# A change to a kernel

A Trainium2 kernel in raw Bass. Each change is traced through the code before it is run; then its result is given, and at the end why.

## The kernel

This version passes the check below. Parts that the changes do not touch are left out, as marked.

~~~python
import concourse.bass as bass
# ... lines 2 to 9 stand in the diff
    B, T, E = out.shape
    TT = T // P
    NT = B * TT
    GP = 16
    C0, C1, C2 = (a.shape[1] // B for a in (x0, x1, x2))
    T1, T2 = idx1.shape[0] // GP, idx2.shape[0] // GP
    EM = w0t.shape[1]
# ... lines 17 to 23 stand in the diff
    TOPK = 2
    NTILE = TOPK * NT + NE - 1
    ROW = E + 2
    ID, GATE = E, E + 1
    EPS = 1e-5
# ... lines 29 to 34 stand in the diff
        def sb(name, shape, dt=fp32):
            return ctx.enter_context(nc.sbuf_tensor(name, shape, dt))
        def ps(name, shape):
            return ctx.enter_context(nc.psum_tensor(name, shape, fp32))
# ... lines 39 to 61 stand in the diff
        lng_b = sb("lng_b", [P, E])
# ... lines 63 to 70 stand in the diff
            def part(shape, dt=fp32):
# ... lines 72 to 77 stand in the diff
                if dt != fp32:
                    a = a.bitcast(dt)
                names = "abcd"[:len(shape) - 1]
                if len(shape) == 2:
                    return a
# ... lines 83 to 98 stand in the diff
        st1 = sb("st1", [P, TT, 6])
        mv1 = sb("mv1", [P, TT, 2])
        rs1 = sb("rs1", [P, TT])
# ... lines 102 to 113 stand in the diff
        onT = sb("onT", [KH, 2 * T])
# ... lines 115 to 132 left out
        iota = sb("iota", [P, NTILE])
# ... lines 134 to 164 left out
        BK = ps("BK", [P, 8, 512])
        S, ST, M0, M1 = BK[:, 0:HU, :], BK[:, HU:2 * HU, :], BK[:, 6, :], BK[:, 7, :]
        H = [BK[:, 2 * p:2 * p + 2, :].rearrange("p b n -> p (b n)")[:, 0:FF] for p in range(2)]
# ... lines 168 to 195 stand in the diff
        def moe_loads(sp):
            sp.wait_ge(s["r_tab"], 1)
            sp.wait_ge(s["sc2"], 16 * NT)
            sp.wait_ge(s["sc1"], 16 * NT)
# ... lines 200 to 288 left out
        def moe_vector(dve):
            done = [0]
# ... lines 291 to 378 left out
        def moe_gpsimd(pool):
# ... lines 380 to 382 left out
            pool.wait_ge(s["pool_r"], B)
# ... lines 384 to 386 left out
            pool.wait_ge(s["r_gate2"], 1)
# ... lines 388 to 394 stand in the diff
                pool.wait_ge(s["m_y"], t + 1)
                pool.wait_ge(s[f"m_meta{p}"], 16 * k + 16)
                wait_prev(pool, s["m_add"], 16 * t)
                nc.gpsimd.tensor_tensor(yg8[p][:, :], ysum[p][:, :], meta[p][:, 1:2].to_broadcast([P, E]),
                                        ALU.mult).then_inc(s["m_yg"], 1)
# ... lines 400 to 410 left out
            with pool.Fori(1, NTILE // 2) as k:
                add(2 * k, k, 0)
                add(2 * k + 1, k, 1)
            add(NTILE - 1, NTILE // 2, 0, more=False)
# ... lines 415 to 430 stand in the diff
                (lnb_b[:, :], ln_b.partition_broadcast(P)),
            ]
# ... lines 433 to 466 stand in the diff
                last.then_inc(s["pe_xT"], 1)
# ... lines 468 to 474 stand in the diff
                    last = nc.tensor.matmul(M0[0:T2, EM:2 * EM], x12T[:, at + c * T2:at + (c + 1) * T2],
# ... lines 476 to 486 stand in the diff
                for c in range(TT):
                    o = M0[:, c * E:(c + 1) * E]
                    nc.tensor.matmul(o, y01[:, c * P:(c + 1) * P], wfa[:, :], start=True, stop=False)
                    last = nc.tensor.matmul(o, y2[:, c * P:(c + 1) * P], wfb[:, :], start=False, stop=True)
                last.then_inc(s["pe_h"], 1)
            def f_x1T(n):
                pe.wait_ge(s["dve_x1"], n + 1)
                for c in range(2):
                    for t in range(TT):
# ... lines 496 to 552 stand in the diff
                    pe.wait_ge(s["dve_v"], i + 1)
                pe.wait_ge(s["act_exp"], U * i + u + 1)
# ... lines 555 to 560 left out
            def b_oT(j, t):
                if t == 0:
                    pe.wait_ge(s["act_oT"], U * j + U)
                else:
                    pe.wait_ge(s["dve_on"], TT * j + t)
                for u in range(U):
                    last = transpose(M1[:, u * HU * 32:(u + 1) * HU * 32], oT[:, u, t * P:(t + 1) * P], HU * 32)
                last.then_inc(s["pe_oT"], 1)
            def b_onT(j):
                pe.wait_ge(s["dve_on"], TT * j + TT)
                for c in range(2):
                    for t in range(TT):
                        f = on[:, t, :, :].rearrange("p h d -> p (h d)")
                        last = transpose(M1[0:KH, (c * TT + t) * P:(c * TT + t + 1) * P],
                                         f[:, c * KH:(c + 1) * KH], P)
                last.then_inc(s["pe_onT"], 1)
            def b_y(j):
# ... lines 578 to 584 left out
            def b_x2T(j):
                pe.wait_ge(s["dve_x2"], j + 1)
                for c in range(2):
                    for t in range(TT):
                        last = transpose(M1[0:KH, (c * TT + t) * P:(c * TT + t + 1) * P],
                                         x2c[:, t, c * KH:(c + 1) * KH], P)
                last.then_inc(s["pe_x2T"], 1)
            def b_lg(j):
                pe.wait_ge(s["act_x2T"], j + 1)
# ... lines 594 to 597 left out
                                                start=(c == 0), stop=(c == 1))
# ... lines 599 to 676 stand in the diff
        def _(act):
            act.wait_ge(s["ld_const"], n_const)
# ... lines 679 to 690 stand in the diff
                wait_prev(act, s["pe_h"], n)
                nc.scalar.activation(y01[:, :], M0[:, 0:T], ACT.Identity, bias=bias01[:, :])
                nc.scalar.activation(y2[0:EM, :], M0[0:EM, T:2 * T], ACT.Identity, bias=bias2[:, :]) \
                    .then_inc(s["act_y"], 1)
            def f_x1T(n):
                act.wait_ge(s["pe_x1T"], n + 1)
# ... lines 697 to 714 stand in the diff
                nc.scalar.activation(pT[u % 2][:, :, :], ST[:, :, :], ACT.Exp).then_inc(s["act_exp"], 1)
            def a_oT(i, u):
                act.wait_ge(s["pe_pv"], U * i + u + 1)
                if u == 0:
                    wait_prev(act, s["pe_oT"], TT * i)
                nc.scalar.activation(oT[:, u, :], M1[0:HU * 32, 0:T], ACT.Copy).then_inc(s["act_oT"], 1)
            def b_onT(j):
                act.wait_ge(s["pe_onT"], j + 1)
                wait_prev(act, s["pe_yat"], j)
                nc.scalar.activation(onT[:, :], M1[0:KH, :], ACT.Copy).then_inc(s["act_onT"], 1)
            def b_x2T(j):
                act.wait_ge(s["pe_x2T"], j + 1)
                wait_prev(act, s["pe_lg"], j)
                nc.scalar.activation(x2T[:, :], M1[0:KH, :], ACT.Copy).then_inc(s["act_x2T"], 1)
            def step(i, p, tok, att, clo):
# ... lines 730 to 774 stand in the diff
                last.then_inc(done_st, 1)
                apart(dve)
# ... lines 777 to 785 left out
            def f_h(n):
                dve.wait_ge(s["pe_h"], n + 1)
                dst = hr[:, ds(TT * n, TT), :]
# ... lines 789 to 791 left out
                dve.wait_ge(s["dve_h"], n + 1)
# ... lines 793 to 795 left out
            def f_x1(n):
                dve.wait_ge(s["pool_rs1"], n + 1)
# ... lines 798 to 808 stand in the diff
                nc.vector.tensor_copy(v[p][:, :, :, 0:HD],
                                      M0[:, 0:TT * E].rearrange("p (t h d) -> p t h d", t=TT, d=HD)) \
# ... lines 811 to 827 stand in the diff
                    wait_prev(dve, s["pe_onT"], j)
                m = M1[:, 0:HEADS * 32].rearrange("p (h d) -> p h d", d=32)
                nc.vector.reciprocal(rden[:, t, :], m[:, :, HD]).then_inc(s["dve_rden"], 1)
                dve.wait_ge(s["dve_rden"], TT * j + t + 1)
# ... lines 832 to 834 left out
            def b_yb(j):
# ... lines 836 to 858 left out
            def b_lg(j):
                dve.wait_ge(s["pe_lg"], j + 1)
                nc.vector.tensor_copy(lg[:, ds(TT * j, TT), :], M1[:, 0:TT * NE].rearrange("p (t e) -> p t e", e=NE)) \
# ... lines 862 to 899 stand in the diff
        def _(pool):
# ... lines 901 to 905 left out
                .then_inc(s["pool_init"], 1)
# ... lines 907 to 915 stand in the diff
                                             bass.IndirectOffsetOnAxis(i1[:, g:g + 1], 0)).then_inc(s["ga1"], 16)
            pool.wait_ge(s["ld_idx0"], 16)
            for c in range(TT):
                for g in range(GP):
# ... lines 920 to 930 stand in the diff
                    .then_inc(s["pool_xs"], 1)
            def rsqrt(rs, mv, var, ready, free, added, done, n):
                pool.wait_ge(ready, n + 1)
                wait_prev(pool, free, n)
# ... lines 935 to 944 stand in the diff
                    rsqrt(rs1, mv1, var1, s["dve_mv1"], s["dve_x1"], s["pool_var1"], s["pool_rs1"], n)
                if clo:
                    hj = hr[:, ds(TT * j, TT), :]
                    pool.wait_ge(s["dve_yn"], j + 1)
                    nc.gpsimd.tensor_tensor(yg[:, :, :], yn[:, :, :], lng_b[:, :].unsqueeze(1).to_broadcast([P, TT, E]),
                                            ALU.mult).then_inc(s["pool_ln"], 1)
                    pool.wait_ge(s["pool_ln"], 2 * j + 1)
                    nc.gpsimd.tensor_tensor(yl[:, :, :], yg[:, :, :], lnb_b[:, :].unsqueeze(1).to_broadcast([P, TT, E]),
# ... lines 953 to 960 stand in the diff
            over_images(pool, step)
# ... lines 962 to 973 left out
def kernel(**inputs):
# ... lines 975 to 980 left out
    B, C, H, _ = x.shape
    T, P = 256, 128
# ... lines 983 to 987 left out
    arrays = {
# ... lines 989 to 995 left out
        "ew1": a["L0_ffn_W1"], "eb1": a["L0_ffn_b1"], "ew2": a["L0_ffn_W2"], "eb2": a["L0_ffn_b2"],
# ... lines 997 to 1003 stand in the diff
    nc = bacc.Bacc("TRN2", target_bir_lowering=False, num_devices=1)
# ... lines 1005 to 1010 left out
~~~

## The check

Each version is built for the chip and then run in the instruction-level simulator with its race detector on. The run must end, and the outputs must be finite and agree with the reference within bounds. A version can fail by a data race, a semaphore race, a deadlock, NaN or inf, wrong values, a read of memory that it has not written, or a refusal by the build. The simulator fills memory that was never written with NaN and refuses most reads of bytes that still belong to an earlier tile.

## Change 1, to the kernel above

~~~diff
--- before.py
+++ after.py
@@ -2,8 +2,8 @@
 from concourse import mybir
 from contextlib import ExitStack
 def vit_tower(nc, x0, x1, x2, w0t, w1t, w2t, b012, wft, bf, idx0, idx1, idx2, w_qkv, w_out, b_out, ln_g, ln_b,
-              wrt, ew1, eb1, ew2, eb2, c_ident, c_tri, c_interp1, c_interp2, c_kone, c_iota, out):
-    fp32, i32 = mybir.dt.float32, mybir.dt.int32
+              wrt, ew1, eb1, ew2, eb2, c_ident, c_tri, c_interp1, c_interp2, c_iota, out):
+    fp32, bf16, i32 = mybir.dt.float32, mybir.dt.bfloat16, mybir.dt.int32
     ALU, ACT, AX = mybir.AluOpType, mybir.ActivationFunctionType, mybir.AxisListType
     ds = bass.ds
     P = 128
@@ -17,7 +17,11 @@
     KH = E // 2
     HD, HEADS = 16, E // 16
     U, HU = 4, HEADS // 4
-    G = HEADS // 4
+    HH = HEADS // 2
+    NPART = 3
+    QPART, KPART = (0, 0, 1, 1, 0, 2), (0, 1, 0, 1, 2, 0)
+    KS = len(QPART) * HD
+    KM = KS + NPART
     NX1, NX2 = GP * C1 // KH, GP * C2 // KH
     NE, DM, FF = ew1.shape
     FC = FF // P
@@ -29,6 +33,8 @@
     SCALE = 1.0 / HD ** 0.5
     HILO = 512 // P
     xs_d = nc.dram_tensor("slot_rows", (NTILE * P, ROW), fp32).ap()
+    g2_d = nc.dram_tensor("level2_patches", (idx2.shape[0], x2.shape[1]), fp32).ap()
+    qk_d = nc.dram_tensor("qk_parts", (2, 2, NPART, E, T), bf16).ap()
     acc_d = nc.dram_tensor("acc_rows", (NT * P + P, E), fp32).ap()
     ctx = ExitStack()
     with ctx:
@@ -39,23 +45,22 @@
         def sem(name):
             return ctx.enter_context(nc.semaphore(name))
         ident = sb("ident", [P, P])
+        ident16 = sb("ident16", [P, P], bf16)
         tri = sb("tri", [P, P])
         ones = sb("ones", [P, P])
-        kone = sb("kone", [P, 1])
         mhalf = sb("mhalf", [P, TT])
         epsc = sb("epsc", [P, TT])
-        m1c = sb("m1c", [T1, T])
-        m2c = sb("m2c", [T2, T])
-        w0s = sb("w0s", [GP * C0, EM])
+        bd = sb("bd", [P, P])
+        rr = sb("rr", [P, T])
+        bd2 = sb("bd2", [P, EM])
+        rr2 = sb("rr2", [P, T])
         w1s = sb("w1s", [KH, NX1, EM])
         w2s = sb("w2s", [KH, NX2, EM])
         bias01 = sb("bias01", [P, 1])
         bias2 = sb("bias2", [EM, 1])
         wfa = sb("wfa", [P, E])
         wfb = sb("wfb", [EM + 1, E])
-        wq = sb("wq", [KH, 2, G * P])
-        wk = sb("wk", [KH, 2, G * P])
-        wv = sb("wv", [KH, 2, E])
+        wqkv = sb("wqkv", [KH, 2, 3 * E])
         wo = sb("wo", [KH, 2, E])
         wr = sb("wr", [KH, 2, NE])
         bout_b = sb("bout_b", [P, E])
@@ -63,8 +68,11 @@
         lnb_b = sb("lnb_b", [P, E])
         i0 = sb("i0", [P, TT, GP], i32)
         i1 = sb("i1", [T1, GP], i32)
-        i2 = sb("i2", [T2, GP], i32)
-        n_shared = GP * B * (C2 + C1 + TT * C0)
+        i2 = sb("i2", [P, T2 * GP // P], i32)
+        g1 = sb("g1", [T1, GP, B * C1])
+        g0 = sb("g0", [P, TT, GP, B * C0])
+        g2 = sb("g2", [P, T2 * GP // P, B * C2])
+        n_shared = 17000
         shared = sb("shared", [P, n_shared])
         def carve():
             at = [0]
@@ -72,6 +80,8 @@
                 n = 1
                 for d in shape[1:]:
                     n *= d
+                if dt == bf16:
+                    n //= 2
                 a = shared[0:shape[0], at[0]:at[0] + n]
                 at[0] += n
                 assert at[0] <= n_shared
@@ -83,16 +93,10 @@
                 return a.rearrange(f"p ({' '.join(names)}) -> p {' '.join(names)}",
                                    **dict(zip(names[1:], shape[2:])))
             return part
-        early = carve()
-        g2 = early([T2, GP, B * C2])
-        g1 = early([T1, GP, B * C1])
-        g0 = early([P, TT, GP, B * C0])
         xs0 = sb("xs0", [P, TT, GP, C0])
         xs1 = sb("xs1", [T1, GP, C1])
-        xs2 = sb("xs2", [T2, GP, C2])
-        x0T = sb("x0T", [GP * C0, T])
+        xs2 = [sb(f"xs2{p}", [T2, GP, C2]) for p in range(2)]
         x12T = sb("x12T", [KH, NX1 * T1 + NX2 * T2])
-        o12 = sb("o12", [T1, 2 * EM])
         y01 = sb("y01", [P, T])
         y2 = sb("y2", [EM + 1, T])
         hr = sb("hr", [P, NT, E])
@@ -102,12 +106,17 @@
         var1 = sb("var1", [P, TT])
         xn1 = sb("xn1", [P, TT, E])
         x1T = sb("x1T", [KH, 2, T])
-        qT = [sb(f"qT{p}", [P, G, T]) for p in range(2)]
-        kT = [sb(f"kT{p}", [P, G, T]) for p in range(2)]
+        early = carve()
+        qk = early([KH, 2, NPART, 2, T], bf16)
+        qkr = [early([KH, 2 * T]) for which in range(2)]
+        qs = [early([KM, HEADS, T], bf16) for p in range(2)]
+        ks = [early([KM, HEADS, T], bf16) for p in range(2)]
         v = [sb(f"v{p}", [P, TT, HEADS, 2 * HD]) for p in range(2)]
-        negmax = sb("negmax", [P, TT, HEADS, 32])
-        qa = sb("qa", [P, G, T])
-        pT = [sb(f"pT{p}", [P, HU, 2 * T]) for p in range(2)]
+        negmax = sb("negmax", [P, TT, HEADS])
+        nmr = sb("nmr", [P, 2, TT, HH])
+        nm = sb("nm", [P, 2, TT, NPART, HH], bf16)
+        nmT = sb("nmT", [NPART * HH, 2, T], bf16)
+        pT = [early([P, HU, 2 * T]) for p in range(2)]
         oT = sb("oT", [HU * 32, U, T])
         rden = sb("rden", [P, TT, HEADS])
         on = sb("on", [P, TT, HEADS, HD])
@@ -168,28 +177,35 @@
         XT = [BK[:, 4 + p, :] for p in range(2)]
         Y = [BK[:, 6 + p, 0:E] for p in range(2)]
         names = ("ld_const ld_idx0 ld_idx1 ld_idx2 ga0 ga1 ga2 ld_w dve_init pool_init pool_zero ld_pad pool_xs "
-                 "pe_xT pe_o12 pe_y pe_h pe_x1T pe_q01 pe_q2k0 pe_k12 pe_v pe_s pe_nmT pe_st pe_pv "
-                 "pe_oT pe_onT pe_yat pe_x2T pe_lg act_xT act_o12 act_y act_x1T act_q01 act_q2k0 act_exp "
-                 "act_oT act_onT act_x2T dve_max dve_qa dve_on dve_rden dve_h dve_st1 dve_mv1 dve_x1 dve_k12 dve_v "
+                 "pe_xT pe_o12 pe_y pe_h pe_x1T pe_q pe_k pe_v pe_s pe_nmT pe_st pe_pv "
+                 "pe_oT pe_onT pe_yat pe_x2T pe_lg act_xT act_o12 act_y act_x1T act_q act_k act_nmT act_exp "
+                 "act_oT act_onT act_x2T dve_max dve_nmp dve_nm dve_on dve_rden dve_h dve_st1 dve_mv1 dve_x1 dve_q dve_k dve_q3 dve_k3 pool_q pool_k dve_v "
                  "dve_yb dve_st2 dve_mv2 dve_yn dve_st3 dve_mv3 dve_x2 dve_lg pool_rs1 pool_rs2 pool_rs3 "
-                 "pool_var1 pool_var2 pool_var3 pool_ln pool_h2 pool_r st_acc "
+                 "ld_xs20 ld_xs21 st_g2 st_qk0 st_qk1 ld_qk0 ld_qk1 ld_mx0 ld_mx1 pool_var1 pool_var2 pool_var3 pool_ln pool_h2 pool_r st_acc "
                  "r_dve r_ls r_exp r_cnt pe_rank pe_tot r_slot r_gate1 r_gate2 r_tab sc1 sc2 "
                  "m_x0 m_x1 m_wa0 m_wa1 m_wb0 m_wb1 m_b0 m_b1 m_tr m_xT m_s1 m_gelu m_s2 m_y m_yg m_add m_meta0 m_meta1 out_done").split()
         s = {n: sem(n) for n in names}
-        n_const = 20 * 16
+        N_QK = 16 * 2 * len(QPART)
+        n_const = 16 * 16
         block = ctx.enter_context(nc.Block())
         def over_images(eng, step):
             step(-1, 1, True, False, False)
             step(0, 0, True, True, False)
             step(1, 1, True, True, True)
             step(2, 0, True, True, True)
-            with eng.Fori(1, (B - 2) // 2) as k:
+            with eng.Fori(1, B // 2 - 2) as k:
                 step(2 * k + 1, 1, True, True, True)
                 step(2 * k + 2, 0, True, True, True)
+            step(B - 3, (B - 3) % 2, True, True, True)
+            step(B - 2, (B - 2) % 2, True, True, True)
             step(B - 1, (B - 1) % 2, False, True, True)
             step(B, B % 2, False, False, True)
         def apart(eng):
             eng.wait_ge(s["ld_const"], n_const)
+        def more(n):
+            return not isinstance(n, int) or n + 1 < B
+        def half(i, p):
+            return (i - p) // 2
         def wait_prev(eng, which, count):
             if not (isinstance(count, int) and count <= 0):
                 eng.wait_ge(which, count)
@@ -388,7 +404,7 @@
             for t in range(NT):
                 nc.gpsimd.indirect_dma_start(xs_d, bass.IndirectOffsetOnAxis(slot[1][:, t:t + 1], 0),
                                              xrow[:, t, :], None).then_inc(s["sc2"], 16)
-            pool.wait_ge(s["st_acc"], 16 * B)
+            pool.wait_ge(s["st_acc"], 16)
             def load_meta(t, p):
                 pool.dma_start(meta[p][:, :], xs_d[ds(t * P, P), E:ROW]).then_inc(s[f"m_meta{p}"], 16)
             def add(t, k, p, more=True):
@@ -415,16 +431,15 @@
         @block.sync
         def _(sp):
             sp.dma_start(i0[:, :, :], idx0.rearrange("(c p g) -> p c g", c=TT, g=GP)).then_inc(s["ld_idx0"], 16)
-            sp.dma_start(i2[:, :], idx2.rearrange("(p g) -> p g", g=GP)).then_inc(s["ld_idx2"], 16)
+            sp.dma_start(i2[:, :], idx2.rearrange("(p c) -> p c", p=P)).then_inc(s["ld_idx2"], 16)
             sp.dma_start(i1[:, :], idx1.rearrange("(p g) -> p g", g=GP)).then_inc(s["ld_idx1"], 16)
             consts = [
-                (ident[:, :], c_ident), (tri[:, :], c_tri), (kone[:, :], c_kone), (m1c[:, :], c_interp1),
-                (m2c[:, :], c_interp2), (iota[:, :], c_iota), (w0s[:, :], w0t),
+                (ident[:, :], c_ident), (tri[:, :], c_tri), (iota[:, :], c_iota),
                 (w1s[:, :, :], w1t.rearrange("(c p) e -> p c e", p=KH)),
                 (w2s[:, :, :], w2t.rearrange("(c p) e -> p c e", p=KH)),
                 (bias01[:, :], b012[0:P, :]), (bias2[:, :], b012[P:P + EM, :]),
                 (wfa[:, :], wft[0:P, :]), (wfb[0:EM, :], wft[P:E, :]), (wfb[EM:EM + 1, :], bf),
-                (wv[:, :, :], w_qkv[:, 2 * E:3 * E].rearrange("(c p) n -> p c n", p=KH)),
+                (wqkv[:, :, :], w_qkv.rearrange("(c p) n -> p c n", p=KH)),
                 (wo[:, :, :], w_out.rearrange("(c p) n -> p c n", p=KH)),
                 (wr[:, :, :], wrt.rearrange("(c p) n -> p c n", p=KH)),
                 (bout_b[:, :], b_out.partition_broadcast(P)), (lng_b[:, :], ln_g.partition_broadcast(P)),
@@ -433,34 +448,66 @@
             for dst, src in consts:
                 sp.dma_start(dst, src).then_inc(s["ld_const"], 16)
             sp.wait_ge(s["dve_init"], 1)
-            for dst, at in ((wq, 0), (wk, E)):
-                for c in range(2):
-                    sp.dma_start(dst[:, c, :].rearrange("p (h d) -> p h d", d=32)[:, :, 0:HD],
-                                 w_qkv[c * KH:(c + 1) * KH, at:at + E].rearrange("p (h d) -> p h d", d=HD)) \
-                        .then_inc(s["ld_w"], 16)
+            for dst, src in ((bd[0:GP * C0, 0:EM], w0t), (rr[P - T1:P, :], c_interp1), (rr2[0:T2, :], c_interp2)):
+                sp.dma_start(dst, src).then_inc(s["ld_w"], 16)
             sp.wait_ge(s["pool_init"], 3)
             sp.dma_start(xs_d.rearrange("(t p) n -> p t n", p=P),
                          padrow[:, :].unsqueeze(1).to_broadcast([P, NTILE, ROW])).then_inc(s["ld_pad"], 16)
             sp.dma_start(acc_d[NT * P:NT * P + P, :], padrow[:, 0:E]).then_inc(s["ld_pad"], 16)
-            with sp.Fori(0, B) as j:
-                sp.wait_ge(s["pool_r"], j + 1)
-                sp.dma_start(acc_d[ds(j * T, T), :].rearrange("(t p) e -> p t e", p=P),
-                             hr[:, ds(TT * j, TT), :]).then_inc(s["st_acc"], 16)
+            def a_mx(i, p, v):
+                sp.wait_ge(s["act_nmT"], 2 * i + v + 1)
+                for part in range(NPART):
+                    sp.dma_start(qs[p][KS + part:KS + part + 1, v * HH:(v + 1) * HH, :],
+                                 nmT[part * HH:(part + 1) * HH, v, :]).then_inc(s[f"ld_mx{p}"], 16)
+            def f_qk(n, p, m):
+                apart(sp)
+                sp.wait_ge(s["dve_k3"], n + 1)
+                wait_prev(sp, s["pe_st"], U * (n - 1))
+                sp.dma_start(qk_d[p].rearrange("a b (c r) t -> r a b c t", r=KH), qk[:, :, :, :, :]) \
+                    .then_inc(s[f"st_qk{p}"], 16)
+                sp.wait_ge(s[f"st_qk{p}"], 16 * m + 16)
+                for dst, a, parts in ((qs[p], 0, QPART), (ks[p], 1, KPART)):
+                    for r, b in enumerate(parts):
+                        sp.dma_start(dst[r * HD:(r + 1) * HD, :, :],
+                                     qk_d[p, a, b].rearrange("(h d) t -> d h t", d=HD)) \
+                            .then_inc(s[f"ld_qk{p}"], 16)
+            def f_xs2(n, p):
+                wait_prev(sp, s["pe_xT"], n - 1)
+                sp.dma_start(xs2[p][:, :, :], g2_d.rearrange("(t g) (b c) -> b t g c", g=GP, c=C2)[ds(n, 1)]
+                             .rearrange("a t g c -> (a t) g c")).then_inc(s[f"ld_xs2{p}"], 16)
+            def step(i, p, tok, att, clo):
+                if tok and more(i + 1):
+                    f_xs2(i + 2, p)
+                if att:
+                    a_mx(i, p, 0)
+                    a_mx(i, p, 1)
+                if tok:
+                    f_qk(i + 1, 1 - p, half(i + 1, 1 - p))
+            sp.wait_ge(s["ga2"], 16 * (T2 * GP // P))
+            sp.dma_start(g2_d.rearrange("(p c) n -> p c n", p=P), g2[:, :, :]).then_inc(s["st_g2"], 16)
+            sp.wait_ge(s["st_g2"], 16)
+            f_xs2(0, 0)
+            over_images(sp, step)
+            sp.wait_ge(s["pool_r"], B)
+            sp.dma_start(acc_d[0:NT * P, :].rearrange("(t p) e -> p t e", p=P), hr[:, :, :]).then_inc(s["st_acc"], 16)
             moe_loads(sp)
         @block.tensor
         def _(pe):
             pe.wait_ge(s["ld_const"], n_const)
-            pe.wait_ge(s["ld_w"], 64)
-            pe.wait_ge(s["dve_init"], 2)
+            pe.wait_ge(s["ld_w"], 48)
+            pe.wait_ge(s["dve_init"], 3)
             def transpose(dst, src, n):
                 return nc.tensor.matmul(dst, src, ident[0:n, 0:n], start=True, stop=True, is_transpose=True)
-            def f_xT(n):
+            def f_xT(n, p):
+                if isinstance(n, int) and n == 0:
+                    pe.wait_ge(s["pool_xs"], 1)
+                    pe.wait_ge(s["ld_xs20"], 16)
                 for c in range(TT):
                     transpose(M0[0:GP * C0, c * P:(c + 1) * P], xs0[:, c, :, :].rearrange("p g c -> p (g c)"), P)
                 f = xs1[:, :, :].rearrange("p g c -> p (g c)")
                 for c in range(NX1):
                     transpose(M0[0:KH, T + c * T1:T + (c + 1) * T1], f[:, c * KH:(c + 1) * KH], T1)
-                f = xs2[:, :, :].rearrange("p g c -> p (g c)")
+                f = xs2[p][:, :, :].rearrange("p g c -> p (g c)")
                 at = T + NX1 * T1
                 for c in range(NX2):
                     last = transpose(M0[0:KH, at + c * T2:at + (c + 1) * T2], f[:, c * KH:(c + 1) * KH], T2)
@@ -468,7 +515,7 @@
             def f_o12(n):
                 pe.wait_ge(s["act_xT"], n + 1)
                 for c in range(NX1):
-                    nc.tensor.matmul(M0[0:T1, 0:EM], x12T[:, c * T1:(c + 1) * T1], w1s[:, c, :],
+                    nc.tensor.matmul(M0[P - T1:P, 0:EM], x12T[:, c * T1:(c + 1) * T1], w1s[:, c, :],
                                      start=(c == 0), stop=(c == NX1 - 1))
                 at = NX1 * T1
                 for c in range(NX2):
@@ -476,11 +523,9 @@
                                             w2s[:, c, :], start=(c == 0), stop=(c == NX2 - 1))
                 last.then_inc(s["pe_o12"], 1)
             def f_y(n):
-                apart(pe)
                 pe.wait_ge(s["act_o12"], n + 1)
-                nc.tensor.matmul(M0[0:EM, 0:T], w0s[:, :], x0T[:, :], start=True, stop=True)
-                nc.tensor.matmul(M0[EM:2 * EM, 0:T], o12[:, 0:EM], m1c[:, :], start=True, stop=True)
-                nc.tensor.matmul(M0[0:EM, T:2 * T], o12[0:T2, EM:2 * EM], m2c[:, :], start=True, stop=True) \
+                nc.tensor.matmul(M0[:, 0:T], bd[:, :], rr[:, :], start=True, stop=True)
+                nc.tensor.matmul(M0[0:EM, T:2 * T], bd2[:, :], rr2[:, :], start=True, stop=True) \
                     .then_inc(s["pe_y"], 1)
             def f_h(n):
                 pe.wait_ge(s["act_y"], n + 1)
@@ -496,57 +541,47 @@
                         last = transpose(M0[0:KH, (c * TT + t) * P:(c * TT + t + 1) * P],
                                          xn1[:, t, c * KH:(c + 1) * KH], P)
                 last.then_inc(s["pe_x1T"], 1)
-            def project(dst, w, g):
-                for c in range(2):
-                    last = nc.tensor.matmul(dst, w[:, c, g * P:(g + 1) * P], x1T[:, c, :],
-                                            start=(c == 0), stop=(c == 1))
-                return last
-            def f_q01(n):
-                pe.wait_ge(s["act_x1T"], n + 1)
-                project(M0[:, 0:T], wq, 0)
-                project(M0[:, T:2 * T], wq, 1).then_inc(s["pe_q01"], 1)
-            def f_q2k0(n):
-                pe.wait_ge(s["act_q01"], n + 1)
-                project(M0[:, 0:T], wq, 2)
-                project(M0[:, T:2 * T], wk, 0).then_inc(s["pe_q2k0"], 1)
-            def f_k12(n):
-                pe.wait_ge(s["act_q2k0"], n + 1)
-                project(M0[:, 0:T], wk, 1)
-                project(M0[:, T:2 * T], wk, 2).then_inc(s["pe_k12"], 1)
+            def f_qk(n, which, free, done):
+                pe.wait_ge(free, n + 1)
+                for h in range(2):
+                    at = which * E + h * KH
+                    for c in range(2):
+                        last = nc.tensor.matmul(M0[0:KH, h * T:(h + 1) * T], wqkv[:, c, at:at + KH], x1T[:, c, :],
+                                                start=(c == 0), stop=(c == 1))
+                last.then_inc(done, 1)
             def f_v(n):
-                pe.wait_ge(s["dve_k12"], n + 1)
+                pe.wait_ge(s["dve_k"], n + 1)
                 for t in range(TT):
                     for c in range(2):
                         last = nc.tensor.matmul(M0[:, t * E:(t + 1) * E], x1T[:, c, t * P:(t + 1) * P],
-                                                wv[:, c, :], start=(c == 0), stop=(c == 1))
+                                                wqkv[:, c, 2 * E:3 * E], start=(c == 0), stop=(c == 1))
                 last.then_inc(s["pe_v"], 1)
             def a_s(i, p, u):
                 if u == 0:
-                    pe.wait_ge(s["act_q2k0"], i + 1)
-                    pe.wait_ge(s["dve_k12"], i + 1)
+                    pe.wait_ge(s[f"ld_qk{p}"], N_QK * half(i, p) + N_QK)
                 wait_prev(pe, s["dve_max"], U * i + u)
                 for t in range(TT):
                     for a in range(HU):
-                        g, r = divmod(HU * u + a, 4)
-                        rows = slice(32 * r, 32 * r + 32)
-                        last = nc.tensor.matmul(S[:, a, t * T:(t + 1) * T], qT[p][rows, g, t * P:(t + 1) * P],
-                                                kT[p][rows, g, :], start=True, stop=True)
+                        h = HU * u + a
+                        last = nc.tensor.matmul(S[:, a, t * T:(t + 1) * T], qs[p][0:KS, h, t * P:(t + 1) * P],
+                                                ks[p][0:KS, h, :], start=True, stop=True)
                 last.then_inc(s["pe_s"], 1)
-            def a_nmT(i, g):
-                pe.wait_ge(s["dve_max"], U * i + g + 2)
+            def a_nmT(i, v):
+                pe.wait_ge(s["dve_nm"], 2 * i + v + 1)
                 for t in range(TT):
-                    last = transpose(M1[:, t * P:(t + 1) * P],
-                                     negmax[:, t, 4 * g:4 * g + 4, :].rearrange("p h d -> p (h d)"), P)
+                    last = nc.tensor.matmul(M1[0:NPART * HH, t * P:(t + 1) * P],
+                                            nm[:, v, t, :, :].rearrange("p a h -> p (a h)"), ident16[:, :],
+                                            start=True, stop=True)
                 last.then_inc(s["pe_nmT"], 1)
             def a_st(i, p, u):
-                pe.wait_ge(s["dve_qa"], G * i + min(u + 1, G))
+                if u % 2 == 0:
+                    pe.wait_ge(s[f"ld_mx{p}"], 16 * NPART * (2 * half(i, p) + u // 2 + 1))
                 wait_prev(pe, s["act_exp"], U * i + u)
                 for t in range(TT):
                     for a in range(HU):
-                        g, r = divmod(HU * u + a, 4)
-                        rows = slice(32 * r, 32 * r + 32)
-                        last = nc.tensor.matmul(ST[:, a, t * T:(t + 1) * T], kT[p][rows, g, t * P:(t + 1) * P],
-                                                qa[rows, g, :], start=True, stop=True)
+                        h = HU * u + a
+                        last = nc.tensor.matmul(ST[:, a, t * T:(t + 1) * T], ks[p][:, h, t * P:(t + 1) * P],
+                                                qs[p][:, h, :], start=True, stop=True)
                 last.then_inc(s["pe_st"], 1)
             def a_pv(i, p, u):
                 if u == 0:
@@ -599,78 +634,75 @@
                 last.then_inc(s["pe_lg"], 1)
             def step(i, p, tok, att, clo):
                 n, j = i + 1, i - 1
+                if tok:
+                    f_xT(n, 1 - p)
+                if clo:
+                    b_oT(j, 0)
                 if att:
                     a_s(i, p, 0)
                 if clo:
-                    b_oT(j, 0)
+                    b_oT(j, 1)
+                if tok:
+                    f_o12(n)
                 if att:
                     a_s(i, p, 1)
                 if clo:
-                    b_oT(j, 1)
+                    b_onT(j)
+                if tok:
+                    f_y(n)
                 if att:
                     if clo:
-                        pe.wait_ge(s["dve_on"], TT * j + TT)
-                    if tok:
-                        pe.wait_ge(s["dve_v"], n)
-                        pe.wait_ge(s["pool_xs"], n + 1)
+                        pe.wait_ge(s["act_onT"], j + 1)
                     a_nmT(i, 0)
-                if tok:
-                    if not att:
-                        pe.wait_ge(s["pool_xs"], n + 1)
-                    f_xT(n)
+                    a_s(i, p, 2)
+                if tok:
+                    f_h(n)
+                if clo:
+                    if att:
+                        pe.wait_ge(s["act_nmT"], 2 * i + 1)
+                    b_y(j)
+                if att:
+                    a_s(i, p, 3)
+                    pe.wait_ge(s["dve_yb"], j + 1) if clo else pe.wait_ge(s["act_nmT"], 2 * i + 1)
+                    a_nmT(i, 1)
+                if tok:
+                    f_x1T(n)
                 if att:
                     a_st(i, p, 0)
-                    a_s(i, p, 2)
-                if tok:
-                    f_o12(n)
+                if tok:
+                    f_qk(n, 0, s["act_x1T"], s["pe_q"])
+                if att:
+                    pe.wait_ge(s["act_nmT"], 2 * i + 2)
+                    a_pv(i, p, 0)
+                    a_st(i, p, 1)
+                if tok:
+                    f_qk(n, 1, s["dve_q"], s["pe_k"])
+                if att:
+                    pe.wait_ge(s["act_oT"], U * i + 1)
+                    a_pv(i, p, 1)
+                    a_st(i, p, 2)
+                if clo:
+                    pe.wait_ge(s["act_oT"], U * i + 2) if att else pe.wait_ge(s["dve_yb"], j + 1)
+                    b_x2T(j)
+                if att:
+                    pe.wait_ge(s["act_x2T"], j + 1) if clo else pe.wait_ge(s["act_oT"], U * i + 2)
+                    a_pv(i, p, 2)
+                    a_st(i, p, 3)
+                if tok:
+                    if more(n):
+                        pe.wait_ge(s[f"ld_xs2{p}"], 16 * half(n + 1, p) + 16)
+                        pe.wait_ge(s["pool_xs"], n + 2)
+                    f_v(n)
                 if clo:
                     if att:
-                        pe.wait_ge(s["dve_qa"], G * i + 1)
-                    b_onT(j)
-                if att:
-                    pe.wait_ge(s["act_onT"], j + 1) if clo else pe.wait_ge(s["dve_qa"], G * i + 1)
-                    a_nmT(i, 1)
-                    a_st(i, p, 1)
-                if tok:
-                    f_y(n)
-                if att:
-                    pe.wait_ge(s["dve_qa"], G * i + 2)
-                    a_pv(i, p, 0)
-                    a_s(i, p, 3)
-                if clo:
-                    if att:
-                        pe.wait_ge(s["act_oT"], U * i + 1)
-                    b_y(j)
-                if tok:
-                    f_h(n)
-                if att:
-                    pe.wait_ge(s["dve_yb"], j + 1) if clo else pe.wait_ge(s["act_oT"], U * i + 1)
-                    a_nmT(i, 2)
-                    a_st(i, p, 2)
-                    pe.wait_ge(s["dve_qa"], G * i + 3)
-                    a_pv(i, p, 1)
-                    a_st(i, p, 3)
-                if tok:
-                    f_x1T(n)
-                if att:
-                    pe.wait_ge(s["act_oT"], U * i + 2)
-                    a_pv(i, p, 2)
-                if tok:
-                    f_q01(n)
-                    f_q2k0(n)
-                if att:
-                    pe.wait_ge(s["act_oT"], U * i + 3)
+                        pe.wait_ge(s["act_oT"], U * i + 3)
+                    b_lg(j)
+                if att:
+                    pe.wait_ge(s["dve_lg"], j + 1) if clo else pe.wait_ge(s["act_oT"], U * i + 3)
                     a_pv(i, p, 3)
                 if tok:
-                    f_k12(n)
-                if clo:
-                    pe.wait_ge(s["act_oT"], U * i + 4) if att else pe.wait_ge(s["dve_yb"], j + 1)
-                    b_x2T(j)
-                    b_lg(j)
-                if tok:
-                    f_v(n)
-                if clo and att:
-                    pe.wait_ge(s["dve_lg"], j + 1)
+                    apart(pe)
+                    pe.wait_ge(s["dve_v"], n + 1)
             over_images(pe, step)
             moe_tensor(pe)
         @block.scalar
@@ -679,12 +711,12 @@
             def f_xT(n):
                 act.wait_ge(s["pe_xT"], n + 1)
                 wait_prev(act, s["pe_y"], n)
-                nc.scalar.activation(x0T[:, :], M0[0:GP * C0, 0:T], ACT.Copy)
+                nc.scalar.activation(rr[0:GP * C0, :], M0[0:GP * C0, 0:T], ACT.Copy)
                 nc.scalar.activation(x12T[:, :], M0[0:KH, T:2 * T], ACT.Copy).then_inc(s["act_xT"], 1)
             def f_o12(n):
                 act.wait_ge(s["pe_o12"], n + 1)
-                nc.scalar.activation(o12[:, 0:EM], M0[0:T1, 0:EM], ACT.Copy)
-                nc.scalar.activation(o12[0:T2, EM:2 * EM], M0[0:T2, EM:2 * EM], ACT.Copy) \
+                nc.scalar.activation(bd[P - T1:P, EM:2 * EM], M0[P - T1:P, 0:EM], ACT.Copy)
+                nc.scalar.activation(bd2[0:T2, :], M0[0:T2, EM:2 * EM], ACT.Copy) \
                     .then_inc(s["act_o12"], 1)
             def f_y(n):
                 act.wait_ge(s["pe_y"], n + 1)
@@ -697,18 +729,15 @@
                 wait_prev(act, s["pe_v"], n)
                 nc.scalar.activation(x1T[:, :, :].rearrange("p c t -> p (c t)"), M0[0:KH, :], ACT.Copy) \
                     .then_inc(s["act_x1T"], 1)
-            def f_q01(n, p):
-                act.wait_ge(s["pe_q01"], n + 1)
-                wait_prev(act, s["pe_s"], U * (n - 1))
-                wait_prev(act, s["pe_st"], U * (n - 1))
-                wait_prev(act, s["dve_qa"], G * (n - 1))
-                nc.scalar.activation(qT[p][:, 0:2, :].rearrange("p g t -> p (g t)"), M0[:, :], ACT.Copy,
-                                     scale=SCALE).then_inc(s["act_q01"], 1)
-            def f_q2k0(n, p):
-                act.wait_ge(s["pe_q2k0"], n + 1)
-                nc.scalar.activation(qT[p][:, 2, :], M0[:, 0:T], ACT.Copy, scale=SCALE)
-                nc.scalar.activation(kT[p][:, 0, :], M0[:, T:2 * T], ACT.Identity, bias=kone[:, :]) \
-                    .then_inc(s["act_q2k0"], 1)
+            def f_qk(n, p, which, scale, ready, done):
+                act.wait_ge(ready, n + 1)
+                if which == 0:
+                    wait_prev(act, s[f"st_qk{1 - p}"], 16 * half(n + 1, 1 - p))
+                nc.scalar.activation(qk[:, which, 0, :, :].rearrange("p h t -> p (h t)"), M0[0:KH, :], ACT.Copy,
+                                     scale=scale).then_inc(done, 1)
+            def a_nmT(i, v):
+                act.wait_ge(s["pe_nmT"], 2 * i + v + 1)
+                nc.scalar.activation(nmT[:, v, :], M1[0:NPART * HH, 0:T], ACT.Copy).then_inc(s["act_nmT"], 1)
             def a_exp(i, u):
                 act.wait_ge(s["pe_st"], U * i + u + 1)
                 wait_prev(act, s["pe_pv"], U * i + u - 1)
@@ -730,45 +759,49 @@
                 n, j = i + 1, i - 1
                 if tok:
                     f_xT(n)
+                    f_o12(n)
+                if clo:
+                    b_onT(j)
+                if tok:
+                    f_y(n)
+                if att:
+                    a_nmT(i, 0)
+                    a_nmT(i, 1)
+                if tok:
+                    f_x1T(n)
                 if att:
                     a_exp(i, 0)
                 if tok:
-                    f_o12(n)
-                if clo:
-                    b_onT(j)
-                if att:
+                    f_qk(n, 1 - p, 0, SCALE, s["pe_q"], s["act_q"])
+                if att:
+                    a_oT(i, 0)
                     a_exp(i, 1)
                 if tok:
-                    f_y(n)
-                if att:
-                    a_oT(i, 0)
+                    f_qk(n, 1 - p, 1, 1.0, s["pe_k"], s["act_k"])
+                if att:
+                    a_oT(i, 1)
                     a_exp(i, 2)
-                    a_oT(i, 1)
+                if clo:
+                    b_x2T(j)
+                if att:
+                    a_oT(i, 2)
                     a_exp(i, 3)
-                if tok:
-                    f_x1T(n)
-                if att:
-                    a_oT(i, 2)
-                if tok:
-                    f_q01(n, 1 - p)
-                    f_q2k0(n, 1 - p)
-                if att:
                     a_oT(i, 3)
-                if clo:
-                    b_x2T(j)
             over_images(act, step)
             moe_scalar(act)
         @block.vector
         def _(dve):
-            nc.vector.memset(wq[:, :, :], 0.0)
-            nc.vector.memset(wk[:, :, :], 0.0).then_inc(s["dve_init"], 1)
+            for a in (bd, rr, bd2):
+                nc.vector.memset(a[:, :], 0.0)
+            nc.vector.memset(rr2[:, :], 0.0).then_inc(s["dve_init"], 1)
             for p in range(2):
                 nc.vector.memset(v[p][:, :, :, :], 1.0)
-            nc.vector.memset(negmax[:, :, :, :], 0.0)
+                nc.vector.memset(ks[p][KS:KM, :, :], 1.0)
             nc.vector.memset(ones[:, :], 1.0)
             nc.vector.memset(y2[EM:EM + 1, :], 1.0).then_inc(s["dve_init"], 1)
             dve.wait_ge(s["dve_init"], 2)
             dve.wait_ge(s["ld_const"], n_const)
+            nc.vector.tensor_copy(ident16[:, :], ident[:, :]).then_inc(s["dve_init"], 1)
             def norm_stats(src, st, mv, done_st, done_mv, n):
                 for t in range(TT):
                     last = nc.vector.bn_stats(st[:, t, :], src(t))
@@ -798,11 +831,16 @@
                 wait_prev(dve, s["pe_x1T"], n)
                 normalize(lambda t: xn1[:, t, :], lambda t: hr[:, ds(TT * n + t, 1), :].rearrange("p a e -> p (a e)"),
                           mv1, rs1).then_inc(s["dve_x1"], 1)
-            def f_k12(n, p):
-                dve.wait_ge(s["pe_k12"], n + 1)
-                wait_prev(dve, s["pe_st"], U * (n - 1))
-                nc.vector.tensor_scalar(kT[p][:, 1:3, :].rearrange("p g t -> p (g t)"), M0[:, :], kone[:, :],
-                                        None, ALU.add).then_inc(s["dve_k12"], 1)
+            def f_qk(n, which, scale, ready, done):
+                dve.wait_ge(ready, n + 1)
+                nc.vector.scalar_tensor_tensor(qkr[which][:, :], M0[0:KH, :], scale,
+                                               qk[:, which, 0, :, :].rearrange("p h t -> p (h t)"),
+                                               ALU.mult, ALU.subtract).then_inc(done, 1)
+            def f_qk3(n, which, ready, done):
+                dve.wait_ge(ready, n + 1)
+                nc.vector.tensor_tensor(qk[:, which, 2, :, :].rearrange("p h t -> p (h t)"), qkr[which][:, :],
+                                        qk[:, which, 1, :, :].rearrange("p h t -> p (h t)"),
+                                        ALU.subtract).then_inc(done, 1)
             def f_v(n, p):
                 dve.wait_ge(s["pe_v"], n + 1)
                 wait_prev(dve, s["pe_pv"], U * (n - 1))
@@ -811,17 +849,21 @@
                     .then_inc(s["dve_v"], 1)
             def a_max(i, u):
                 dve.wait_ge(s["pe_s"], U * i + u + 1)
-                if u == 0:
-                    wait_prev(dve, s["pe_nmT"], G * i)
-                nc.vector.tensor_reduce(negmax[:, :, HU * u:HU * u + HU, HD].rearrange("p t h -> p h t"),
+                nc.vector.tensor_reduce(negmax[:, :, HU * u:HU * u + HU].rearrange("p t h -> p h t"),
                                         S[:, :, :].rearrange("p a (t k) -> p a t k", t=TT), AX.X, ALU.max,
                                         negate=True).then_inc(s["dve_max"], 1)
-            def a_qa(i, p, g):
-                dve.wait_ge(s["pe_nmT"], G * i + g + 1)
-                if g == 0:
-                    wait_prev(dve, s["pe_st"], U * i)
-                nc.vector.tensor_tensor(qa[:, g, :], M1[:, 0:T], qT[p][:, g, :], ALU.add) \
-                    .then_inc(s["dve_qa"], 1)
+            def a_nm(i, v):
+                dve.wait_ge(s["dve_max"], U * i + 2 * v + 2)
+                wait_prev(dve, s["pe_nmT"], 2 * i)
+                m, at = negmax[:, :, v * HH:(v + 1) * HH], NPART * (2 * i + v)
+                nc.vector.tensor_copy(nm[:, v, :, 0, :], m).then_inc(s["dve_nmp"], 1)
+                dve.wait_ge(s["dve_nmp"], at + 1)
+                nc.vector.tensor_tensor(nmr[:, v, :, :], m, nm[:, v, :, 0, :], ALU.subtract).then_inc(s["dve_nmp"], 1)
+                dve.wait_ge(s["dve_nmp"], at + 2)
+                nc.vector.tensor_copy(nm[:, v, :, 1, :], nmr[:, v, :, :]).then_inc(s["dve_nmp"], 1)
+                dve.wait_ge(s["dve_nmp"], at + 3)
+                nc.vector.tensor_tensor(nm[:, v, :, 2, :], nmr[:, v, :, :], nm[:, v, :, 1, :], ALU.subtract) \
+                    .then_inc(s["dve_nm"], 1)
             def b_on(j, t):
                 dve.wait_ge(s["pe_oT"], TT * j + t + 1)
                 if t == 0:
@@ -862,38 +904,41 @@
                     .then_inc(s["dve_lg"], 1)
             def step(i, p, tok, att, clo):
                 n, j = i + 1, i - 1
+                if clo:
+                    b_on(j, 0)
                 if att:
                     a_max(i, 0)
                 if clo:
-                    b_on(j, 0)
+                    b_on(j, 1)
                 if att:
                     a_max(i, 1)
-                if clo:
-                    b_on(j, 1)
-                if att:
-                    a_qa(i, p, 0)
+                    a_nm(i, 0)
                     a_max(i, 2)
-                    a_qa(i, p, 1)
+                if tok:
+                    f_h(n)
+                if clo:
+                    b_yb(j)
+                if att:
                     a_max(i, 3)
-                if clo:
-                    b_yb(j)
-                if tok:
-                    f_h(n)
-                if att:
-                    a_qa(i, p, 2)
+                    a_nm(i, 1)
+                if tok:
+                    f_x1(n)
                 if clo:
                     b_yn(j)
                 if tok:
-                    f_x1(n)
+                    f_qk(n, 0, SCALE, s["act_q"], s["dve_q"])
                 if clo:
                     b_stats(j)
                 if tok:
-                    f_k12(n, 1 - p)
+                    f_qk3(n, 0, s["pool_q"], s["dve_q3"])
+                    f_qk(n, 1, 1.0, s["act_k"], s["dve_k"])
                 if clo:
                     b_x2(j)
+                if tok:
+                    f_qk3(n, 1, s["pool_k"], s["dve_k3"])
+                    f_v(n, 1 - p)
+                if clo:
                     b_lg(j)
-                if tok:
-                    f_v(n, 1 - p)
             over_images(dve, step)
             moe_vector(dve)
         @block.gpsimd
@@ -907,9 +952,9 @@
             nc.gpsimd.iota(xrow[:, :, ID].bitcast(i32), [[P, NT]], base=0, channel_multiplier=1) \
                 .then_inc(s["pool_init"], 1)
             pool.wait_ge(s["ld_idx2"], 16)
-            for g in range(GP):
-                nc.gpsimd.indirect_dma_start(g2[:, g, :], None, x2,
-                                             bass.IndirectOffsetOnAxis(i2[:, g:g + 1], 0)).then_inc(s["ga2"], 16)
+            for c in range(T2 * GP // P):
+                nc.gpsimd.indirect_dma_start(g2[:, c, :], None, x2,
+                                             bass.IndirectOffsetOnAxis(i2[:, c:c + 1], 0)).then_inc(s["ga2"], 16)
             pool.wait_ge(s["ld_idx1"], 16)
             for g in range(GP):
                 nc.gpsimd.indirect_dma_start(g1[:, g, :], None, x1,
@@ -920,11 +965,10 @@
                     nc.gpsimd.indirect_dma_start(g0[:, c, g, :], None, x0,
                                                  bass.IndirectOffsetOnAxis(i0[:, c, g:g + 1], 0)) \
                         .then_inc(s["ga0"], 16)
-            for k, n in (("ga2", GP), ("ga1", GP), ("ga0", TT * GP)):
+            for k, n in (("ga1", GP), ("ga0", TT * GP)):
                 pool.wait_ge(s[k], 16 * n)
             def f_xs(n):
                 wait_prev(pool, s["pe_xT"], n)
-                nc.gpsimd.tensor_copy(xs2[:, :, :], g2[:, :, ds(n * C2, C2)])
                 nc.gpsimd.tensor_copy(xs1[:, :, :], g1[:, :, ds(n * C1, C1)])
                 nc.gpsimd.tensor_copy(xs0[:, :, :, :].rearrange("p t g c -> p (t g) c"),
                                       g0[:, :, :, ds(n * C0, C0)].rearrange("p t g c -> p (t g) c")) \
@@ -935,10 +979,17 @@
                 nc.gpsimd.tensor_tensor(var[:, :], mv[:, :, 1], epsc[:, :], ALU.add).then_inc(added, 1)
                 pool.wait_ge(added, n + 1)
                 nc.gpsimd.tensor_tensor(rs[:, :], var[:, :], mhalf[:, :], ALU.pow).then_inc(done, 1)
+            def f_qk2(n, which, ready, done):
+                apart(pool)
+                pool.wait_ge(ready, n + 1)
+                nc.gpsimd.tensor_copy(qk[:, which, 1, :, :].rearrange("p h t -> p (h t)"), qkr[which][:, :]) \
+                    .then_inc(done, 1)
             def step(i, p, tok, att, clo):
                 n, j = i + 1, i - 1
-                if tok:
-                    f_xs(n)
+                if isinstance(n, int) and n == 0:
+                    f_xs(0)
+                if tok and more(n):
+                    f_xs(n + 1)
                 if clo:
                     rsqrt(rs2, mv2, var2, s["dve_mv2"], s["dve_yn"], s["pool_var2"], s["pool_rs2"], j)
                 if tok:
@@ -953,8 +1004,15 @@
                                             ALU.add).then_inc(s["pool_ln"], 1)
                     pool.wait_ge(s["pool_ln"], 2 * j + 2)
                     nc.gpsimd.tensor_tensor(hj, hj, yl[:, :, :], ALU.add).then_inc(s["pool_h2"], 1)
+                    apart(pool)
                     pool.wait_ge(s["pool_h2"], j + 1)
+                if tok:
+                    f_qk2(n, 0, s["dve_q"], s["pool_q"])
+                if clo:
                     rsqrt(rs3, mv3, var3, s["dve_mv3"], s["dve_x2"], s["pool_var3"], s["pool_rs3"], j)
+                if tok:
+                    f_qk2(n, 1, s["dve_k"], s["pool_k"])
+                if clo:
                     pool.wait_ge(s["dve_x2"], j + 1)
                     nc.gpsimd.tensor_copy(xrow[:, ds(TT * j, TT), 0:E], x2c[:, :, :])
                     nc.gpsimd.tensor_tensor(hj, hj, x2c[:, :, :], ALU.add).then_inc(s["pool_r"], 1)
@@ -997,7 +1055,6 @@
         "c_ident": np.eye(P, dtype=np.float32), "c_tri": np.triu(np.ones((P, P), np.float32), 1),
         "c_interp1": _interpolation(a[k + "idx1"].size // 16, T),
         "c_interp2": _interpolation(a[k + "idx2"].size // 16, T),
-        "c_kone": (np.arange(P) % 32 == 16).astype(np.float32)[:, None],
         "c_iota": np.tile(np.arange(2 * B * T // P + 15, dtype=np.float32), (P, 1)),
     }
     arrays = {n: np.ascontiguousarray(v) for n, v in arrays.items()}
~~~

### Trace

1. The diff, hunk by hunk.
   - Signature and constants: `c_kone` goes; `bf16`, `HH`, `NPART = 3`, `KS`, `KM` come; DRAM gains `g2_d` and `qk_d`.
   - Constants in SBUF: `bd`, `rr`, `bd2`, `rr2`, `ident16`, `wqkv` replace `w0s`, `m1c`, `m2c`, `wq`, `wk`, `wv`.
   - `g0`, `g1`, `g2` leave `shared`; `qk`, `qkr`, `qs`, `ks`, `pT` enter it; `n_shared = 17000`.
   - `negmax` shrinks; `nm`, `nmr`, `nmT` are new; `xs2` becomes a pair.
   - Semaphores: `ld_xs2{p}`, `st_qk{p}`, `ld_qk{p}`, `ld_mx{p}`, `pool_q`, `pool_k`, `dve_nm` and others. `n_const = 16 * 16`.
   - `over_images` peels two more steps.
   - Sync gains `a_mx`, `f_qk`, `f_xs2` and a step; `st_acc` becomes one DMA.
   - Tensor, scalar, vector and gpsimd: new projections, new max path, new step order in M0 and M1.

2. Shapes. The code fits EM = 64, E = 192, KH = 96, HEADS = 12, HU = 3, HH = 6, T1 = 64, T2 = 16, C0 = 3, C1 = 12, C2 = 48. With these, `x12T` has 2·64 + 8·16 = 256 columns, equal to `M0[0:KH, T:2 * T]`. KS = 6·16 = 96 and KM = 99, so the partitions fit and `ks[p][KS:KM]` starts at 96.

3. Carving. In fp32 words: `qk` 1536, `qkr` 2·512, `qs` and `ks` 4·1536, `pT` 2·1536. The sum is 11776, below 17000. The other carve is left out, so its assertion cannot be checked. B is not printed, so no SBUF total can be formed.

4. Constants count. The list now holds `ident`, `tri`, `iota`, `w1s`, `w2s`, two biases, `wfa`, two `wfb`, `wqkv`, `wo`, `wr`, `bout_b`, `lng_b`, `lnb_b`: 16 DMAs, 256 increments. `ld_w` gets 3·16 = 48, and PE waits for 48. `dve_init` reaches 3 with `ident16`. These counts agree.

5. Are unwritten bytes read by the 128-row matmul of `f_y`? DVE zeroes `bd`, `rr`, `bd2`, `rr2` before `dve_init` 1, and sync loads after it. ACT writes `bd[P - T1:P, EM:2 * EM]` from M0 partitions 64 to 127, the same lanes. The product gives w0ᵀx0 in rows 0 to 63 and the interpolation in rows 64 to 127. ACT's `wait_prev(act, s["pe_y"], n)` protects the reuse of `rr` and `bd`.

6. Loop coverage. `Fori(1, B // 2 - 2)` ends at k = B/2 - 3, whose second step is B - 4. Steps B - 3 and B - 2 follow explicitly. No image is skipped.

7. The q and k parts. ACT writes part 0, then DVE forms `qkr` after `act_q`. Pool copies it after `dve_q`, and DVE forms part 2 after `pool_q`. PE reuses M0 for k only after `dve_q`. Could ACT overwrite `qk` while the store of image n-1 reads it? For n = 1, p = 1 the wait is `st_qk0` ≥ 16·half(2, 0) = 16, which is that store. For n = 2 it is `st_qk1` ≥ 16·half(3, 1) = 16. Closed by that `wait_prev`.

8. `ld_qk{p}`. Each image issues 2·6 DMAs, 192 increments, and `a_s` waits for 192·half + 192. The next batch on the same parity is issued only after `wait_prev(sp, s["pe_st"], U * (n - 1))`, which covers image n-2. The wait takes the whole batch, and the next batch is ordered behind it. The 5-dimension store pattern folds: the strides of a, b and c nest exactly, since E = 2·KH.

9. `ld_xs2{p}`. Image 0 uses `ld_xs20` ≥ 16. Image 2 is loaded after `pe_xT` ≥ 1, so after PE consumed image 0. PE waits `16 * half(n + 1, p) + 16`, one DMA per wait. Closed.

10. Deadlock in step 0. PE runs `f_xT(1)`, `a_s` 0, `f_o12`, `a_s` 1, `f_y`, `a_nmT` 0, `a_s` 2, `f_h`, `a_s` 3, `a_nmT` 1, `f_x1T`, `a_st` 0. DVE runs max 0, max 1, `a_nm` 0, max 2, `f_h`, max 3, `a_nm` 1. ACT takes `f_y`, then both `a_nmT`. Sync passes `f_xs2(2, 0)` on `pe_xT` ≥ 1, then serves both `a_mx`. Nothing waits backwards. In step 1, `b_onT` precedes `a_nmT` on PE and ACT alike. `b_y`, `b_yb` and `a_nmT` 1 line up, and `b_x2` comes on DVE after `dve_k`, whose PE input precedes `b_x2T`. No cycle is found.

11. The max rows. `a_nm` makes three parts; `dve_nmp` advances 3 per call, matching `at = NPART * (2 * i + v)`. PE turns 18 columns into `M1[0:18]`, and ACT copies them to `nmT`. `ident16` is written before PE passes `dve_init` 3. Sync then copies rows of `nmT` into `qs[p][KS + part]`. The destination slice is [1, 6, 256] and the source [6, 256]; the element counts agree, and whether the builder takes them is not printed.

12. Who counts those copies? `a_mx(i, p, 0)` waits `act_nmT` ≥ 2i + 1 and issues three DMAs on `ld_mx{p}`. `a_mx(i, p, 1)` waits only for `act_nmT` ≥ 2i + 2 and issues three more on the same `ld_mx{p}`. Between them sync does not wait for `ld_mx{p}` or for PE.
    The reader is `pe.wait_ge(s[f"ld_mx{p}"], 16 * NPART * (2 * half(i, p) + u // 2 + 1))`. For i = 0, u = 0 it is 48; for u = 2 it is 96.

13. Can v = 1 increments arrive before the wait for 48 is met? PE issues `a_nmT(i, 1)` before `a_st(i, p, 0)`, so `act_nmT` = 2 needs nothing from the 48 wait. All six DMAs may be in flight: 40 increments from v = 0 and 8 from v = 1 also make 48. The Trainium skill's DMA page says that two DMAs in flight on one semaphore let the later one's early engine completions fill the count, and that completion is not FIFO per issuing engine. Issue on the same sync queue therefore does not rescue it. PE could then read `qs[p]` rows 96 to 98 of heads 0 to 5 before they landed.

14. Does any other line order them? `pe.wait_ge(s["act_nmT"], 2 * i + 2)` stands after `a_st(i, p, 0)` and concerns ACT only. The wait for 96 at u = 2 is the full total and sound; the one for 48 is not. It recurs at 48·(2·half + 1) for every image, for i = 2 at 144 of 192. Across images `nmT` is safe, since PE passed the full count in `a_st(i - 1, p, 2)` before `a_nmT(i, 0)`.

15. Remaining places. `st_acc` is one DMA waited at 16, after `pool_r` ≥ B. M0 at the step end is closed by `dve_v` ≥ n + 1, and M1 by the `act_oT`, `act_x2T` and `dve_lg` waits.

16. Weighing. Counts, M0/M1 hand-overs and the engine order close. The intermediate wait on `ld_mx{p}` can be met by increments of different DMAs, unordered with the wait on any schedule by dependency. It is first met at `a_st(0, 0, 0)`. A stale read would be its consequence, so the semaphore race ranks first. Lesser doubts are the builder's view of the `a_mx` shapes and the unseen carve. The forecast is a semaphore race.

Verdict before the run: it fails with a semaphore race (chance of passing: 17 in 100).

### Result

The version failed with a semaphore race.

~~~text
SemaphoreRace: SP (I-106) increments semaphore 175:ld_mx0 from 48 to 64 and is not ordered after PE (I-661)'s wait for it >= 48, which can be met by SP (I-102) (incremented it to 16), SP (I-103) (incremented it to 32), SP (I-104) (incremented it to 48) and also by SP (I-103) (incremented it to 32), SP (I-104) (incremented it to 48) and this update: on hardware the wait may pass after either.
~~~

## Trying a fix

Steps 12 to 14 found this fault: I-661 is PE's wait for 48, I-102 to I-104 are the v = 0 copies, and I-106 raises `ld_mx0` from 48 to 64 for v = 1. The repair can separate v = 0 from v = 1; selecting the existing pair by `v` does so.

~~~diff
--- before.py
+++ after.py
@@ -459,5 +459,5 @@
                 for part in range(NPART):
                     sp.dma_start(qs[p][KS + part:KS + part + 1, v * HH:(v + 1) * HH, :],
-                                 nmT[part * HH:(part + 1) * HH, v, :]).then_inc(s[f"ld_mx{p}"], 16)
+                                 nmT[part * HH:(part + 1) * HH, v, :]).then_inc(s[f"ld_mx{v}"], 16)
             def f_qk(n, p, m):
                 apart(sp)
@@ -576,5 +576,5 @@
             def a_st(i, p, u):
                 if u % 2 == 0:
-                    pe.wait_ge(s[f"ld_mx{p}"], 16 * NPART * (2 * half(i, p) + u // 2 + 1))
+                    pe.wait_ge(s[f"ld_mx{u // 2}"], 16 * NPART * (i + 1))
                 wait_prev(pe, s["act_exp"], U * i + u)
                 for t in range(TT):
~~~

Each image adds 48 to each half's semaphore, and PE waits for 48 * (i + 1), the whole batch. The next image's copies for that half follow `act_nmT`, hence PE's `a_nmT(i + 1, v)`, which stands after that wait. Both parities now share a semaphore, but this order keeps them apart. No semaphore is added. The main risk is a second fault hidden by the first, in later images, the left-out MoE carve or the numerical bounds. Chance of passing: 77 in 100.

The patched version passed the check.

The run confirms that the build takes the patched lines and that no race, deadlock or wrong value is found; the patched version was not run on a chip. The patch cures the fault: each half now has its own count. It adds no wait and gives up no overlap or part of the change. Another place would be the wait at `u == 0`, raised to both halves' total, which holds `a_st(i, p, 0)` back for copies that it does not read.

## Why change 1 failed

The deciding rule, in the message and in the Trainium skill's DMA page, is that with DMAs in flight on one semaphore an intermediate count does not say whose data landed. A chip can be harmed. By that page HWDGE writes the unused engines' share at once, so `a_st` may read the max rows too early. Before the change DVE wrote `qa` itself, and its in-order `dve_qa` increments made each subtotal name its writes.

The trace in hindsight. Steps 12 to 14 decided it and hold: they name the shared semaphore, the subtotal and the missing order between the two batches.

Step 11 left open whether the builder takes the [1, 6, 256] against [6, 256] copy, and step 3 left the other carve open, its lines being left out. Both are settled for the build: the failing version was built and reached the simulator, and the patched version keeps the copy's operands and the carves. Steps 7, 8 and 9, on `qk`, `ld_qk{p}` and `ld_xs2{p}`, agree with the pass, as does the absence of a cycle in step 10. No second fault showed.

To carry over. When a change issues two batches of DMAs on one semaphore and a reader waits for the first batch's subtotal, check that the second batch's increments are ordered after that wait, or after the first batch's increments, as they are when the issuing engine itself waits for the first batch before it issues the second. An issue gate that the reader opens before its wait gives neither order. Separate semaphores for the batches also remove the fault.
